# A change to a kernel

A Trainium2 kernel in Tile for eight cores. Each change is traced through the code before it is run; then its result is given, and at the end why.

## The inputs

From the reference program:

~~~python
kernel_name = 'mk_xattn_seq_d2_seqx_r2_5af85a'
~~~

The reference program's inputs, by name, type and shape, before any split over the cores:

~~~text
x: bfloat16 [16, 256, 512]
ctx_1024: bfloat16 [16, 256, 512]
L0_xattn_ln1_g: bfloat16 [512]
L0_xattn_ln1_b: bfloat16 [512]
L0_xattn_ln2_g: bfloat16 [512]
L0_xattn_ln2_b: bfloat16 [512]
L0_xattn_ln3_g: bfloat16 [512]
L0_xattn_ln3_b: bfloat16 [512]
L0_xattn_a1_wq: bfloat16 [512, 512]
L0_xattn_a1_wk: bfloat16 [512, 512]
L0_xattn_a1_wv: bfloat16 [512, 512]
L0_xattn_a1_wo: bfloat16 [512, 512]
L0_xattn_a1_bo: bfloat16 [512]
L0_xattn_a2_wq: bfloat16 [512, 512]
L0_xattn_a2_wk: bfloat16 [512, 512]
L0_xattn_a2_wv: bfloat16 [512, 512]
L0_xattn_a2_wo: bfloat16 [512, 512]
L0_xattn_a2_bo: bfloat16 [512]
L0_xattn_ff_w1: bfloat16 [512, 4096]
L0_xattn_ff_b1: bfloat16 [4096]
L0_xattn_ff_w2: bfloat16 [2048, 512]
L0_xattn_ff_b2: bfloat16 [512]
L0_xattn_d_q1: bfloat16 [1]
L0_xattn_d_k1: bfloat16 [1]
L0_xattn_d_v1: bfloat16 [1]
L0_xattn_d_w1: bfloat16 [1]
L0_xattn_d_q2: bfloat16 [1]
L0_xattn_d_k2: bfloat16 [1]
L0_xattn_d_v2: bfloat16 [1]
L0_xattn_d_w2: bfloat16 [1]
L1_xattn_ln1_w: bfloat16 [512]
L1_xattn_ln1_b: bfloat16 [512]
L1_xattn_ln2_w: bfloat16 [512]
L1_xattn_ln2_b: bfloat16 [512]
L1_xattn_Wq: bfloat16 [512, 512]
L1_xattn_bq: bfloat16 [512]
L1_xattn_Wk: bfloat16 [512, 512]
L1_xattn_bk: bfloat16 [512]
L1_xattn_Wv: bfloat16 [512, 512]
L1_xattn_bv: bfloat16 [512]
~~~

## The kernel

This version passes the check below.

~~~python
import concourse.tile as tile
from concourse import mybir
from concourse.masks import make_identity
from concourse.kernels.custom_comms.mesh import tile_mesh_allgather_device
F32 = mybir.dt.float32
BF = mybir.dt.bfloat16
F16 = mybir.dt.float16
I8 = mybir.dt.int8
I32 = mybir.dt.int32
A = mybir.AluOpType
AF = mybir.ActivationFunctionType
AX = mybir.AxisListType
D = 512
N = 256
NB = 2
SCALE0 = 32 ** -0.5
MAGIC = 1024.0
def input_shard_spec():
    s = ("core_a", "core_b", "hbm")
    return {"x": (s, None, None), "ctx_1024": (s, None, None)}
def kernel(tc, ins, outs):
    nc = tc.nc
    I = {k.replace("L0_xattn_", "a_").replace("L1_xattn_", "l_"): v for k, v in ins.items()}
    out = outs[0]
    with (
        tc.sbuf_pool(name="const", bufs=1) as cp,
        tc.sbuf_pool(name="work", bufs=2) as wp,
        tc.sbuf_pool(name="soft", bufs=3) as sp,
        tc.psum_pool(name="psS", bufs=2) as psS,
        tc.psum_pool(name="psM", bufs=2) as psM,
        tc.psum_pool(name="psA", bufs=1) as psA,
        tc.psum_pool(name="psT", bufs=1) as psT,
    ):
        def load_w(name, ncols=D, rows=D, tag=None):
            k = rows // 128
            t = cp.tile([128, k, ncols], BF, name=name, tag=tag or name)
            nc.sync.dma_start(out=t[:], in_=I[name][:, :].rearrange("(k p) n -> p k n", p=128))
            return t
        def kpn(ap):
            return ap.rearrange("(k p) n -> p k n", p=128)
        def load_T(ap, cols, name, tag=None):
            t = cp.tile([128, D // 128, cols], BF, name=name, tag=tag or name)
            nc.sync.dma_start_transpose(t[:], ap)
            return t
        x0 = [cp.tile([128, 2, D], BF, name=f"x0_{b}") for b in range(NB)]
        def load_x(b):
            nc.sync.dma_start(out=x0[b][:], in_=I["x"][b, :, :].rearrange("(t p) d -> p t d", p=128))
        early = ["a_ln1_g", "a_ln1_b"]
        rows = ["a_ln2_g", "a_ln2_b", "a_ln3_g", "a_ln3_b",
                "l_ln1_w", "l_ln1_b", "l_ln2_w", "l_ln2_b", "l_bq", "l_bk"]
        dn = ["a_d_q1", "a_d_k1", "a_d_v1", "a_d_w1", "a_d_q2", "a_d_k2", "a_d_v2", "a_d_w2"]
        prow0 = cp.tile([8, 128], BF, name="prow0")
        prow = cp.tile([72, 128], BF, name="prow")
        drow = cp.tile([1, 8], BF, name="drow")
        small = []
        for i, nme in enumerate(early):
            small.append((prow0[4 * i:4 * i + 4, :], I[nme][:].rearrange("(c p) -> c p", p=128)))
        for i, nme in enumerate(dn):
            small.append((drow[0:1, i:i + 1], I[nme][None, :]))
        bc = {}
        for nme in ("a_a1_bo", "a_a2_bo", "a_ff_b2", "l_bv"):
            bc[nme] = cp.tile([128, D], BF, name="bc_" + nme)
        small.append((bc["a_a1_bo"][:], I["a_a1_bo"][None, :].to_broadcast([128, D])))
        for i, nme in enumerate(rows):
            small.append((prow[4 * i:4 * i + 4, :], I[nme][:].rearrange("(c p) -> c p", p=128)))
        small.append((prow[40:72, :], I["a_ff_b1"][:].rearrange("(c p) -> c p", p=128)))
        for nme in ("a_a2_bo", "a_ff_b2", "l_bv"):
            small.append((bc[nme][:], I[nme][None, :].to_broadcast([128, D])))
        small.reverse()
        def load_small(n):
            for _ in range(n):
                dst, src = small.pop()
                nc.sync.dma_start(out=dst, in_=src)
        ident = cp.tile([128, 128], BF, name="ident")
        make_identity(nc, ident[:])
        load_x(0)
        load_small(10)
        wq1 = load_w("a_a1_wq")
        load_x(1)
        wk1 = load_w("a_a1_wk")
        load_small(1)
        wv1 = load_w("a_a1_wv")
        load_small(4)
        ctxT = load_T(I["ctx_1024"][:, :, :].rearrange("b n d -> (b n) d"), NB * N, "ctxT")
        load_small(2)
        wk2 = load_w("a_a2_wk")
        load_small(2)
        wv2 = load_w("a_a2_wv")
        load_small(2)
        wo1 = load_w("a_a1_wo")
        load_small(2)
        wq2 = load_w("a_a2_wq")
        load_small(len(small))
        wkL = cp.tile([128, 4, D], BF, name="wkL")
        wvL = cp.tile([128, 4, D], BF, name="wvL")
        ctx0 = [cp.tile([128, 2, D], BF, name=f"ctx_{b}") for b in range(NB)]
        def load_ctx(b):
            nc.sync.dma_start(out=ctx0[b][:], in_=I["ctx_1024"][b, :, :].rearrange("(t p) d -> p t d", p=128))
        def load_w1(w1, c, kk):
            nc.sync.dma_start(out=w1[kk][:, :, c], in_=kpn(I["a_ff_w1"][256 * kk:256 * kk + 256, c]))
        def load_w2(w2, i):
            nc.sync.dma_start(out=w2[i][:], in_=kpn(I["a_ff_w2"][512 * i:512 * i + 512, :]))
        def late_loads(wo2, w1, w2):
            late = [lambda: load_ctx(0),
                    lambda: nc.sync.dma_start_transpose(wkL[:], I["l_Wk"][:, :]),
                    lambda: nc.sync.dma_start_transpose(wvL[:], I["l_Wv"][:, :]),
                    lambda: load_ctx(1),
                    lambda: nc.sync.dma_start(out=wo2[:], in_=kpn(I["a_a2_wo"][:, :]))]
            for k in range(4):
                for i in (1, 0):
                    c = slice(2048 * i + 512 * k, 2048 * i + 512 * k + 512)
                    late.append(lambda c=c: (load_w1(w1, c, 0), load_w1(w1, c, 1)))
            for i in range(4):
                late.append(lambda i=i: load_w2(w2, i))
            return late
        ones1 = cp.tile([1, 128], BF, name="ones1")
        nc.vector.memset(ones1[:], 1.0)
        m1024 = cp.tile([128, 1], BF, name="m1024")
        nc.vector.memset(m1024[:], -MAGIC)
        mhalf = cp.tile([128, 2], F32, name="mhalf")
        nc.vector.memset(mhalf[:], -0.5)
        epsc = cp.tile([128, 2], F32, name="epsc")
        nc.vector.memset(epsc[:], 1e-5)
        pc0_ps = psT.tile([128, 8], BF, name="tp")
        nc.tensor.transpose(pc0_ps[:], prow0[:], ident[0:8, 0:8])
        pc0 = cp.tile([128, 8], F32, name="pc0")
        nc.vector.tensor_copy(pc0[:], pc0_ps[:])
        pc = cp.tile([128, 72], F32, name="pc")
        col = {nme: pc0[:, 4 * i:4 * i + 4] for i, nme in enumerate(early)}
        col.update({nme: pc[:, 4 * i:4 * i + 4] for i, nme in enumerate(rows)})
        b1 = pc[:, 40:72]
        def late_params():
            pc_ps = psT.tile([128, 72], BF, name="tp")
            nc.tensor.transpose(pc_ps[:], prow[:], ident[0:72, 0:72])
            nc.vector.tensor_copy(pc[:], pc_ps[:])
        dps = psM.tile([128, 8], F32, name="mm")
        nc.tensor.matmul(dps[:], ones1[:], drow[:], start=True, stop=True)
        dd = cp.tile([128, 8], F32, name="dd")
        nc.vector.tensor_copy(dd[:], dps[:])
        dinv = cp.tile([128, 8], F32, name="dinv")
        nc.vector.reciprocal(dinv[:], dd[:])
        sc = cp.tile([128, 2], F32, name="sc")
        nsc = cp.tile([128, 2], F32, name="nsc")
        dwv = cp.tile([128, 2], F32, name="dwv")
        for i in range(2):
            o = 4 * i
            nc.vector.tensor_scalar(sc[:, i:i + 1], dd[:, o:o + 1], dd[:, o + 1:o + 2], SCALE0, A.mult, A.mult)
            nc.vector.tensor_scalar(nsc[:, i:i + 1], sc[:, i:i + 1], -1.0, None, A.mult)
            nc.vector.tensor_scalar(dwv[:, i:i + 1], dd[:, o + 2:o + 3], dd[:, o + 3:o + 4], None, A.mult)
        fl = cp.tile([128, 8], F32, name="fl")
        for i in range(2):
            nc.vector.tensor_scalar(fl[:, 2 * i:2 * i + 1], sc[:, i:i + 1], nsc[:, i:i + 1], 32.0 * 128 * 128, A.max, A.mult)
            nc.vector.tensor_scalar(fl[:, 2 * i:2 * i + 1], fl[:, 2 * i:2 * i + 1], 60.0, None, A.is_le)
            nc.vector.tensor_scalar(fl[:, 2 * i + 1:2 * i + 2], dd[:, 4 * i + 3:4 * i + 4], 254.5, 1.0, A.mult, A.is_ge)
        nc.vector.tensor_tensor(fl[:, 4:6], fl[:, 0:2], fl[:, 2:4], A.mult)
        fi = cp.tile([128, 1], I32, name="fi")
        nc.vector.tensor_tensor(fi[:], fl[:, 4:5], fl[:, 5:6], A.mult)
        def sreg(name, ap):
            r = nc.scalar.alloc_register(name)
            nc.scalar.reg_load(r, ap.bitcast(I32))
            return r
        rsc = [sreg(f"rsc{i}", sc[0:1, i:i + 1]) for i in range(2)]
        def ln_T(xt, g, bb, name, hT=None):
            st = wp.tile([128, 2, 6], F32, name="st")
            mv = wp.tile([128, 2, 2], F32, name="mv")
            rs = wp.tile([128, 2], F32, name="rs")
            for t in range(2):
                nc.vector.bn_stats(st[:, t, :], xt[:, t, :])
            for t in range(2):
                nc.vector.bn_aggr(mv[:, t, :], st[:, t, :])
            nc.gpsimd.tensor_tensor(rs[:], mv[:, :, 1], epsc[:], A.add)
            nc.gpsimd.tensor_tensor(rs[:], rs[:], mhalf[:], A.pow)
            hn = wp.tile([128, 2, D], BF, name="hn")
            for t in range(2):
                nc.vector.tensor_scalar(hn[:, t, :], xt[:, t, :], mv[:, t, 0:1], rs[:, t:t + 1], A.subtract, A.mult)
            ps = psT.tile([128, 4, N], BF, name="tp")
            if hT is None:
                hT = wp.tile([128, 4, N], BF, name=name, tag="hT", bufs=2)
            for c in range(4):
                for t in range(2):
                    nc.tensor.transpose(ps[:, c, t * 128:(t + 1) * 128], hn[:, t, c * 128:(c + 1) * 128], ident[:])
            for c in range(4):
                nc.vector.tensor_scalar(hT[:, c, :], ps[:, c, :], g[:, c:c + 1], bb[:, c:c + 1], A.mult, A.add)
            return hT
        def proj_T(hT, w, evac):
            for m2 in range(2):
                ps = psM.tile([128, 2, N], F32, name="mm")
                for mm in range(2):
                    m = 2 * m2 + mm
                    for k in range(4):
                        nc.tensor.matmul(ps[:, mm, :], w[:, k, m * 128:(m + 1) * 128], hT[:, k, :],
                                         start=(k == 0), stop=(k == 3))
                evac(m2, ps)
        def proj_N(hT, w, evac):
            for t in range(2):
                ps = psM.tile([128, D], F32, name="mm")
                for k in range(4):
                    nc.tensor.matmul(ps[:], hT[:, k, t * 128:(t + 1) * 128], w[:, k, :],
                                     start=(k == 0), stop=(k == 3))
                evac(t, ps)
        def quant_to(dst, dcol, eng):
            def f(i, ps):
                q8 = wp.tile([128, 512], I8, name="q8", bufs=4)
                src = ps[:] if len(ps.shape) == 2 else ps[:].rearrange("p a b -> p (a b)")
                if eng == "v":
                    nc.vector.tensor_scalar(q8[:], src, dinv[:, dcol:dcol + 1], None, A.mult)
                else:
                    nc.scalar.activation(q8[:], src, AF.Copy, scale=dinv[:, dcol:dcol + 1])
                last_copy[0] = nc.gpsimd.tensor_copy(dst(i), q8[:])
            return f
        last_copy = [None]
        last_act = [None]
        def q_proj(hT, w, dcol, name, eng):
            qT = wp.tile([128, 4, N], BF, name=name, tag=name[0] + "T", bufs=3 if name[0] == "q" else 4)
            proj_T(hT, w, quant_to(lambda i: qT[:, 2 * i:2 * i + 2, :].rearrange("p a b -> p (a b)"), dcol, eng))
            return qT
        def v_proj(hT, w, dcol, name, eng):
            v = wp.tile([128, 2, D], BF, name=name, tag="v", bufs=4)
            proj_N(hT, w, quant_to(lambda i: v[:, i, :], dcol, eng))
            cps = psA.tile([128, 4], F32, name="ao")
            for g in range(4):
                for kt in range(2):
                    nc.tensor.matmul(cps[:, g:g + 1], v[:, kt, g * 128:(g + 1) * 128], m1024[:],
                                     start=(kt == 0), stop=(kt == 1))
            cb = wp.tile([128, 4], F32, name=name + "cb")
            nc.vector.tensor_copy(cb[:], cps[:])
            return v, cb
        def attn0(qT, kT, v, cb, li, fast, late, flush=False):
            aoT = wp.tile([128, 4, N], BF, name="aoT")
            for g in range(4):
                e = sp.tile([128, 2, 4, N], BF if fast else F16, name="e", bufs=3)
                sums = sp.tile([128, 2, 4], F32, name="sums")
                r = sp.tile([128, 2, 4], F32, name="r")
                for pr in range(2):
                    S = psS.tile([128, 2, 2, N], F32, name="S")
                    for qt in range(2):
                        for j in range(2):
                            ro = 32 * (2 * pr + j)
                            nc.tensor.matmul(S[:, j, qt, :], qT[ro:ro + 32, g, qt * 128:(qt + 1) * 128],
                                             kT[ro:ro + 32, g, :], start=True, stop=True)
                    if not fast:
                        mx = sp.tile([128, 2, 2], F32, name="mx")
                        nm = sp.tile([128, 2, 2], F32, name="nm")
                        nc.vector.tensor_reduce(mx[:], S[:], AX.X, A.max)
                        nc.vector.tensor_scalar(nm[:], mx[:], nsc[:, li:li + 1], None, A.mult)
                    for j in range(2):
                        for qt in range(2):
                            h = 2 * pr + j
                            if fast:
                                last_act[0] = nc.scalar.activation(e[:, qt, h, :], S[:, j, qt, :], AF.Exp, scale=rsc[li],
                                                                   accum_out=sums[:, qt, h:h + 1])
                            else:
                                last_act[0] = nc.scalar.activation(e[:, qt, h, :], S[:, j, qt, :], AF.Exp, bias=nm[:, j, qt:qt + 1],
                                                     scale=sc[:, li:li + 1], accum_out=sums[:, qt, h:h + 1])
                nc.vector.tensor_scalar(r[:], sums[:], dd[:, 4 * li + 3:4 * li + 4], None, A.mult)
                nc.vector.reciprocal(r[:], r[:])
                P = sp.tile([128, 2, 4, N], F16, name="P", bufs=3)
                PT = sp.tile([128, 8, N], F16, name="PT", bufs=3)
                for qt in range(2):
                    for h in range(4):
                        nc.vector.tensor_scalar(P[:, qt, h, :], e[:, qt, h, :], r[:, qt, h:h + 1], MAGIC, A.mult, A.add)
                    flat = P[:, qt, :, :].rearrange("p a b -> p (a b)")
                    if not fast:
                        nc.vector.tensor_scalar(flat, flat, MAGIC + 255.0, MAGIC, A.min, A.max)
                    tr = nc.sync.dma_start_transpose(PT[:, :, qt * 128:(qt + 1) * 128], flat)
                    if late and qt == 1:
                        with tc.issue_after(tr.ins):
                            late.pop(0)()
                            while flush and g == 3 and late:
                                late.pop(0)()
                ao = psA.tile([128, N], F32, name="ao")
                for kt in range(2):
                    for h in range(4):
                        nc.tensor.matmul(ao[32 * h:32 * h + 32, :], v[:, kt, g * 128 + 32 * h:g * 128 + 32 * h + 32],
                                         PT[:, 2 * h + kt, :], start=(kt == 0), stop=(kt == 1),
                                         tile_position=(0, 32 * h))
                nc.vector.tensor_scalar(aoT[:, g, :], ao[:], cb[:, g:g + 1], dwv[:, li:li + 1], A.add, A.mult)
            return aoT
        def bias_res(xt, bname, xb):
            for t in range(2):
                nc.gpsimd.tensor_tensor(xb[:, t, :], xt[:, t, :], bc[bname][:], A.add)
            return xb
        def o_proj(aoT, wo, x1):
            proj_N(aoT, wo, lambda t, ps: nc.vector.tensor_tensor(x1[:, t, :], ps[:], x1[:, t, :], A.add))
        def ffn_up(hT, b, w1):
            act = [sp.tile([128, 8, N], BF, name=f"act{b}{i}", tag="eP"[b], bufs=3) for i in range(2)]
            for hc in range(16):
                ps = psM.tile([128, 2, N], F32, name="mm")
                for s in (1, 0):
                    for k in range(4):
                        o = s * 2048 + hc * 128
                        nc.tensor.matmul(ps[:, s, :], w1[k // 2][:, k % 2, o:o + 128], hT[:, k, :],
                                         start=(k == 0), stop=(k == 3))
                gl = wp.tile([128, N], BF, name="gl", tag="q8", bufs=4)
                with tc.issue_after(last_act[0].ins):
                    ga = nc.scalar.activation(gl[:], ps[:, 1, :], AF.Gelu, bias=b1[:, 16 + hc:17 + hc])
                nc.vector.scalar_tensor_tensor(act[hc // 8][:, hc % 8, :], ps[:, 0, :], b1[:, hc:hc + 1], gl[:], A.add, A.mult)
            last_act[0] = ga
            return act
        def ffn_down(act, x3, w2):
            for t in range(2):
                ps = psM.tile([128, D], F32, name="mm")
                for hc in range(16):
                    nc.tensor.matmul(ps[:], act[hc // 8][:, hc % 8, t * 128:(t + 1) * 128], w2[hc // 4][:, hc % 4, :],
                                     start=(hc == 0), stop=(hc == 15))
                nc.vector.tensor_tensor(x3[:, t, :], ps[:], x3[:, t, :], A.add)
        def qk_L(hT, w, bcol, name, qT=None):
            if qT is None:
                qT = wp.tile([128, 4, N], BF, name=name, tag=name[0] + "T", bufs=3 if name[0] == "q" else 4)
            def ev(i, ps):
                for mm in range(2):
                    m = 2 * i + mm
                    nc.scalar.activation(qT[:, m, :], ps[:, mm, :], AF.Identity, bias=bcol[:, m:m + 1])
            proj_T(hT, w, ev)
            return qT
        def v_L(hT, v):
            proj_N(hT, wvL, lambda t, ps: nc.scalar.activation(v[:, t, :], ps[:], AF.Copy))
            return v
        def attnL(qT, kT, v, xb, mine):
            for cc in range(2):
                o = psA.tile([128, 2, 4, 64], F32, name="ao")
                sums = sp.tile([128, 2, 4], F32, name="sumsL")
                r = sp.tile([128, 2, 4], F32, name="rL")
                for ci in range(2):
                    c = 2 * cc + ci
                    S = psS.tile([128, 2, 2, N], F32, name="S")
                    for qt in range(2):
                        for j in range(2):
                            ro = 64 * j
                            nc.tensor.matmul(S[:, j, qt, :], qT[ro:ro + 64, c, qt * 128:(qt + 1) * 128],
                                             kT[ro:ro + 64, c, :], start=True, stop=True)
                    mx = sp.tile([128, 2, 2], F32, name="mx")
                    nm = sp.tile([128, 2, 2], F32, name="nm")
                    nc.vector.tensor_reduce(mx[:], S[:], AX.X, A.max)
                    nc.vector.tensor_scalar(nm[:], mx[:], -0.125, None, A.mult)
                    e = sp.tile([128, 2, 2, N], BF, name="eL", tag="PT", bufs=3)
                    for j in range(2):
                        for qt in range(2):
                            with tc.issue_after(last_act[0].ins):
                                nc.scalar.activation(e[:, qt, j, :], S[:, j, qt, :], AF.Exp, bias=nm[:, j, qt:qt + 1],
                                                     scale=0.125, accum_out=sums[:, qt, 2 * ci + j:2 * ci + j + 1])
                    tp = psT.tile([128, 2, 2, N], BF, name="tp")
                    for j in range(2):
                        for kt in range(2):
                            for qt in range(2):
                                nc.tensor.transpose(tp[:, j, kt, qt * 128:(qt + 1) * 128],
                                                    e[:, qt, j, kt * 128:(kt + 1) * 128], ident[:])
                    eT = sp.tile([128, 2, 2, N], BF, name="eT", tag="e", bufs=3)
                    nc.scalar.activation(eT[:].rearrange("p a b c -> p (a b c)"),
                                         tp[:].rearrange("p a b c -> p (a b c)"), AF.Copy)
                    for qt in range(2):
                        for j in range(2):
                            for kt in range(2):
                                h = 2 * c + j
                                nc.tensor.matmul(o[:, qt, 2 * ci + j, :], eT[:, j, kt, qt * 128:(qt + 1) * 128],
                                                 v[:, kt, h * 64:(h + 1) * 64], start=(kt == 0), stop=(kt == 1))
                nc.vector.reciprocal(r[:], sums[:])
                on = sp.tile([128, 2, 4, 64], F32, name="on", tag="P", bufs=3)
                nc.vector.tensor_tensor(on[:], o[:], r[:].unsqueeze(3).to_broadcast([128, 2, 4, 64]), A.mult)
                hs = slice(256 * cc, 256 * cc + 256)
                eng = nc.vector if cc else nc.gpsimd
                eng.tensor_tensor(mine[:, :, hs], on[:].rearrange("p q h d -> p q (h d)"), xb[:, :, hs], A.add)
        def pre1(hT, eng):
            qT = q_proj(hT, wq1, 0, "q1T", "v")
            kT = q_proj(hT, wk1, 1, "k1T", eng)
            v, cb = v_proj(hT, wv1, 2, "v1", eng)
            return qT, kT, v, cb
        def ln1(b):
            return ln_T(x0[b], col["a_ln1_g"], col["a_ln1_b"], "h1T")
        def kv2(b):
            hT = ctxT[:, :, b * N:(b + 1) * N]
            kT = q_proj(hT, wk2, 5, "k2T", "v")
            v, cb = v_proj(hT, wv2, 6, "v2", "a")
            return kT, v, cb
        def kvL(b):
            hT = ln_T(ctx0[b], col["l_ln2_w"], col["l_ln2_b"], "hcT")
            qk_L(hT, wkL, col["l_bk"], "kLT", kl[b][0])
            v_L(hT, kl[b][1])
        a1 = [None] * 2
        p1 = [None] * 2
        k2 = [None] * 2
        kl = [(cp.tile([128, 4, N], BF, name=f"kLT{b}"), cp.tile([128, 2, D], BF, name=f"vL{b}")) for b in range(NB)]
        q2 = [None] * 2
        x1 = [None] * 2
        a2 = [None] * 2
        x2 = [cp.tile([128, 2, D], F32, name=f"x2_{b}") for b in range(NB)]
        def post1(b):
            x1[b] = wp.tile([128, 2, D], F32, name="x1")
            with tc.issue_after(last_copy[0].ins):
                bias_res(x0[b], "a_a1_bo", x1[b])
            o_proj(a1[b], wo1, x1[b])
            hT = ln_T(x1[b], col["a_ln2_g"], col["a_ln2_b"], "h2T")
            q2[b] = q_proj(hT, wq2, 4, "q2T", "v")
        def post2(b, wo2):
            bias_res(x1[b], "a_a2_bo", x2[b])
            o_proj(a2[b], wo2, x2[b])
            ln_T(x2[b], col["a_ln3_g"], col["a_ln3_b"], "h3T", h3[b])
        h3 = [cp.tile([128, 4, N], BF, name=f"h3T{b}") for b in range(NB)]
        h1 = ln1(0)
        flag = nc.values_load(fi[0:1, 0:1], min_val=0, max_val=1)
        def gather(b, mine):
            every = cp.tile([128, 8, 2 * D], BF, name=f"every{b}", tag=f"big{b}")
            tile_mesh_allgather_device(tc, every[:], mine[:].rearrange("p t d -> p (t d)"), "R p f -> S p R f",
                                       replica_groups=[list(range(8))])
            for t in range(2):
                nc.sync.dma_start(
                    out=out[:, :, :].rearrange("(r b) (t p) d -> p r (b t) d", r=8, t=2)[:, :, 2 * b + t, :],
                    in_=every[:].rearrange("p r (t d) -> p r t d", t=2)[:, :, t, :])
        def preL(b, wqL):
            hT = ln_T(x2[b], col["l_ln1_w"], col["l_ln1_b"], "hLT")
            bias_res(x2[b], "l_bv", x2[b])
            return qk_L(hT, wqL, col["l_bq"], "qLT")
        def arm(fast):
            wo2 = cp.tile([128, 4, D], BF, name="wo2")
            w1 = [cp.tile([128, 2, 4096], BF, name=f"w1_{i}", tag=f"big{i}") for i in range(2)]
            w2 = [cp.tile([128, 4, D], BF, name=f"w2_{i}") for i in range(4)]
            rest = late_loads(wo2, w1, w2)
            p1[0] = pre1(h1, "a")
            a1[0] = attn0(*p1[0], 0, fast, rest)
            p1[1] = pre1(ln1(1), "v")
            late_params()
            k2[0] = kv2(0)
            post1(0)
            a1[1] = attn0(*p1[1], 0, fast, rest)
            k2[1] = kv2(1)
            post1(1)
            a2[0] = attn0(q2[0], *k2[0], 1, fast, rest)
            kvL(0)
            post2(0, wo2)
            a2[1] = attn0(q2[1], *k2[1], 1, fast, rest, flush=True)
            post2(1, wo2)
            act = [None] * 2
            bias_res(x2[0], "a_ff_b2", x2[0])
            act[0] = ffn_up(h3[0], 0, w1)
            kvL(1)
            wqL = cp.tile([128, 4, D], BF, name="wqL", tag="wo2")
            nc.sync.dma_start_transpose(wqL[:], I["l_Wq"][:, :])
            ffn_down(act[0], x2[0], w2)
            bias_res(x2[1], "a_ff_b2", x2[1])
            qL = preL(0, wqL)
            act[1] = ffn_up(h3[1], 1, w1)
            mine = [wp.tile([128, 2, D], BF, name=f"mine{b}", tag="x1") for b in range(NB)]
            attnL(qL, *kl[0], x2[0], mine[0])
            ffn_down(act[1], x2[1], w2)
            gather(0, mine[0])
            qL = preL(1, wqL)
            attnL(qL, *kl[1], x2[1], mine[1])
            gather(1, mine[1])
        with tc.If(flag == 1) as cmp:
            arm(True)
        with cmp.Else():
            arm(False)
~~~

## The check

Each version is built for the chip and then run in the instruction-level simulator with its race detector on. The run must end, and the outputs must be finite and agree with the reference within bounds. A version can fail by a data race, a semaphore race, a deadlock, NaN or inf, wrong values, a read of memory that it has not written, or a refusal by the build. The simulator fills memory that was never written with NaN and refuses most reads of bytes that still belong to an earlier tile. Tile gives a tile its slot at its first write; tiles of one tag take their slots in the order in which the code first writes them, while other ready work may be reordered; a deadlock over slots is found when the kernel is built.

## Change 1, to the kernel above

~~~diff
--- before.py
+++ after.py
@@ -75,6 +75,9 @@
         make_identity(nc, ident[:])
         load_x(0)
         load_small(10)
+        warm = psM.tile([128, 4, 128], F32, name="mm")
+        for i in range(48):
+            nc.tensor.matmul(warm[:, i % 4, :], ident[:], ident[:], start=True, stop=True)
         wq1 = load_w("a_a1_wq")
         load_x(1)
         wk1 = load_w("a_a1_wk")
@@ -96,8 +99,8 @@
         ctx0 = [cp.tile([128, 2, D], BF, name=f"ctx_{b}") for b in range(NB)]
         def load_ctx(b):
             nc.sync.dma_start(out=ctx0[b][:], in_=I["ctx_1024"][b, :, :].rearrange("(t p) d -> p t d", p=128))
-        def load_w1(w1, c, kk):
-            nc.sync.dma_start(out=w1[kk][:, :, c], in_=kpn(I["a_ff_w1"][256 * kk:256 * kk + 256, c]))
+        def load_w1(w1, c, k):
+            nc.sync.dma_start(out=w1[k][:, c], in_=I["a_ff_w1"][128 * k:128 * k + 128, c])
         def load_w2(w2, i):
             nc.sync.dma_start(out=w2[i][:], in_=kpn(I["a_ff_w2"][512 * i:512 * i + 512, :]))
         def late_loads(wo2, w1, w2):
@@ -106,10 +109,11 @@
                     lambda: nc.sync.dma_start_transpose(wvL[:], I["l_Wv"][:, :]),
                     lambda: load_ctx(1),
                     lambda: nc.sync.dma_start(out=wo2[:], in_=kpn(I["a_a2_wo"][:, :]))]
-            for k in range(4):
+            for half in range(2):
                 for i in (1, 0):
-                    c = slice(2048 * i + 512 * k, 2048 * i + 512 * k + 512)
-                    late.append(lambda c=c: (load_w1(w1, c, 0), load_w1(w1, c, 1)))
+                    c = slice(2048 * i + 1024 * half, 2048 * i + 1024 * half + 1024)
+                    for kk in (0, 2):
+                        late.append(lambda c=c, kk=kk: (load_w1(w1, c, kk), load_w1(w1, c, kk + 1)))
             for i in range(4):
                 late.append(lambda i=i: load_w2(w2, i))
             return late
@@ -191,24 +195,25 @@
                         nc.tensor.matmul(ps[:, mm, :], w[:, k, m * 128:(m + 1) * 128], hT[:, k, :],
                                          start=(k == 0), stop=(k == 3))
                 evac(m2, ps)
-        def proj_N(hT, w, evac):
+        def proj_N(hT, w, evac, ks=(0, 1, 2, 3)):
             for t in range(2):
                 ps = psM.tile([128, D], F32, name="mm")
-                for k in range(4):
+                for k in ks:
                     nc.tensor.matmul(ps[:], hT[:, k, t * 128:(t + 1) * 128], w[:, k, :],
-                                     start=(k == 0), stop=(k == 3))
+                                     start=(k == ks[0]), stop=(k == ks[3]))
                 evac(t, ps)
         def quant_to(dst, dcol, eng):
             def f(i, ps):
                 q8 = wp.tile([128, 512], I8, name="q8", bufs=4)
                 src = ps[:] if len(ps.shape) == 2 else ps[:].rearrange("p a b -> p (a b)")
                 if eng == "v":
-                    nc.vector.tensor_scalar(q8[:], src, dinv[:, dcol:dcol + 1], None, A.mult)
+                    first_q[0] = nc.vector.tensor_scalar(q8[:], src, dinv[:, dcol:dcol + 1], None, A.mult)
                 else:
                     nc.scalar.activation(q8[:], src, AF.Copy, scale=dinv[:, dcol:dcol + 1])
                 last_copy[0] = nc.gpsimd.tensor_copy(dst(i), q8[:])
             return f
         last_copy = [None]
+        first_q = [None]
         last_act = [None]
         def q_proj(hT, w, dcol, name, eng):
             qT = wp.tile([128, 4, N], BF, name=name, tag=name[0] + "T", bufs=3 if name[0] == "q" else 4)
@@ -258,7 +263,8 @@
                 PT = sp.tile([128, 8, N], F16, name="PT", bufs=3)
                 for qt in range(2):
                     for h in range(4):
-                        nc.vector.tensor_scalar(P[:, qt, h, :], e[:, qt, h, :], r[:, qt, h:h + 1], MAGIC, A.mult, A.add)
+                        eng = nc.gpsimd if h == 3 else nc.vector
+                        eng.tensor_scalar(P[:, qt, h, :], e[:, qt, h, :], r[:, qt, h:h + 1], MAGIC, A.mult, A.add)
                     flat = P[:, qt, :, :].rearrange("p a b -> p (a b)")
                     if not fast:
                         nc.vector.tensor_scalar(flat, flat, MAGIC + 255.0, MAGIC, A.min, A.max)
@@ -281,7 +287,7 @@
                 nc.gpsimd.tensor_tensor(xb[:, t, :], xt[:, t, :], bc[bname][:], A.add)
             return xb
         def o_proj(aoT, wo, x1):
-            proj_N(aoT, wo, lambda t, ps: nc.vector.tensor_tensor(x1[:, t, :], ps[:], x1[:, t, :], A.add))
+            proj_N(aoT, wo, lambda t, ps: nc.vector.tensor_tensor(x1[:, t, :], ps[:], x1[:, t, :], A.add), (3, 2, 1, 0))
         def ffn_up(hT, b, w1):
             act = [sp.tile([128, 8, N], BF, name=f"act{b}{i}", tag="eP"[b], bufs=3) for i in range(2)]
             for hc in range(16):
@@ -289,7 +295,7 @@
                 for s in (1, 0):
                     for k in range(4):
                         o = s * 2048 + hc * 128
-                        nc.tensor.matmul(ps[:, s, :], w1[k // 2][:, k % 2, o:o + 128], hT[:, k, :],
+                        nc.tensor.matmul(ps[:, s, :], w1[k][:, o:o + 128], hT[:, k, :],
                                          start=(k == 0), stop=(k == 3))
                 gl = wp.tile([128, N], BF, name="gl", tag="q8", bufs=4)
                 with tc.issue_after(last_act[0].ins):
@@ -304,62 +310,87 @@
                     nc.tensor.matmul(ps[:], act[hc // 8][:, hc % 8, t * 128:(t + 1) * 128], w2[hc // 4][:, hc % 4, :],
                                      start=(hc == 0), stop=(hc == 15))
                 nc.vector.tensor_tensor(x3[:, t, :], ps[:], x3[:, t, :], A.add)
-        def qk_L(hT, w, bcol, name, qT=None):
-            if qT is None:
-                qT = wp.tile([128, 4, N], BF, name=name, tag=name[0] + "T", bufs=3 if name[0] == "q" else 4)
+        def k_L(hT, kT):
             def ev(i, ps):
                 for mm in range(2):
                     m = 2 * i + mm
-                    nc.scalar.activation(qT[:, m, :], ps[:, mm, :], AF.Identity, bias=bcol[:, m:m + 1])
-            proj_T(hT, w, ev)
+                    nc.scalar.activation(kT[:, m, :], ps[:, mm, :], AF.Identity, bias=col["l_bk"][:, m:m + 1])
+            proj_T(hT, wkL, ev)
+        def q_L(x, t, wqL):
+            st = wp.tile([128, 6], F32, name="stL")
+            mv = wp.tile([128, 2], F32, name="mvL")
+            rs = wp.tile([128, 1], F32, name="rsL")
+            nc.vector.bn_stats(st[:], x[:, t, :])
+            nc.vector.bn_aggr(mv[:], st[:])
+            nc.gpsimd.tensor_tensor(rs[:], mv[:, 1:2], epsc[:, 0:1], A.add)
+            nc.gpsimd.tensor_tensor(rs[:], rs[:], mhalf[:, 0:1], A.pow)
+            hn = wp.tile([128, D], BF, name="hnL", tag="hn")
+            nc.vector.tensor_scalar(hn[:], x[:, t, :], mv[:, 0:1], rs[:], A.subtract, A.mult)
+            ps = psT.tile([128, 4, 128], BF, name="tp")
+            for c in range(4):
+                nc.tensor.transpose(ps[:, c, :], hn[:, c * 128:(c + 1) * 128], ident[:])
+            hT = wp.tile([128, 4, 128], BF, name="hLT", tag="hT", bufs=2)
+            g, bb = col["l_ln1_w"], col["l_ln1_b"]
+            for c in range(4):
+                nc.vector.tensor_scalar(hT[:, c, :], ps[:, c, :], g[:, c:c + 1], bb[:, c:c + 1], A.mult, A.add)
+            nc.gpsimd.tensor_tensor(x[:, t, :], x[:, t, :], bc["l_bv"][:], A.add)
+            qT = wp.tile([128, 4, 128], BF, name="qLT", tag="qT", bufs=3)
+            pq = psM.tile([128, 4, 128], F32, name="mm")
+            for m in range(4):
+                for k in range(4):
+                    nc.tensor.matmul(pq[:, m, :], wqL[:, k, m * 128:(m + 1) * 128], hT[:, k, :],
+                                     start=(k == 0), stop=(k == 3))
+            for m in range(4):
+                nc.scalar.activation(qT[:, m, :], pq[:, m, :], AF.Identity, bias=col["l_bq"][:, m:m + 1])
             return qT
         def v_L(hT, v):
             proj_N(hT, wvL, lambda t, ps: nc.scalar.activation(v[:, t, :], ps[:], AF.Copy))
             return v
-        def attnL(qT, kT, v, xb, mine):
+        def attnL(qT, kT, v, x, t, mine, done):
             for cc in range(2):
-                o = psA.tile([128, 2, 4, 64], F32, name="ao")
-                sums = sp.tile([128, 2, 4], F32, name="sumsL")
-                r = sp.tile([128, 2, 4], F32, name="rL")
+                S = psS.tile([128, 2, 2, N], F32, name="S")
                 for ci in range(2):
-                    c = 2 * cc + ci
-                    S = psS.tile([128, 2, 2, N], F32, name="S")
-                    for qt in range(2):
-                        for j in range(2):
-                            ro = 64 * j
-                            nc.tensor.matmul(S[:, j, qt, :], qT[ro:ro + 64, c, qt * 128:(qt + 1) * 128],
-                                             kT[ro:ro + 64, c, :], start=True, stop=True)
-                    mx = sp.tile([128, 2, 2], F32, name="mx")
-                    nm = sp.tile([128, 2, 2], F32, name="nm")
-                    nc.vector.tensor_reduce(mx[:], S[:], AX.X, A.max)
-                    nc.vector.tensor_scalar(nm[:], mx[:], -0.125, None, A.mult)
-                    e = sp.tile([128, 2, 2, N], BF, name="eL", tag="PT", bufs=3)
                     for j in range(2):
-                        for qt in range(2):
-                            with tc.issue_after(last_act[0].ins):
-                                nc.scalar.activation(e[:, qt, j, :], S[:, j, qt, :], AF.Exp, bias=nm[:, j, qt:qt + 1],
-                                                     scale=0.125, accum_out=sums[:, qt, 2 * ci + j:2 * ci + j + 1])
-                    tp = psT.tile([128, 2, 2, N], BF, name="tp")
+                        ro = 64 * j
+                        nc.tensor.matmul(S[:, j, ci, :], qT[ro:ro + 64, 2 * cc + ci, :],
+                                         kT[ro:ro + 64, 2 * cc + ci, :], start=True, stop=True)
+                mx = sp.tile([128, 2, 2], F32, name="mx")
+                nm = sp.tile([128, 2, 2], F32, name="nm")
+                sums = sp.tile([128, 2, 2], F32, name="sumsL")
+                r = sp.tile([128, 2, 2], F32, name="rL")
+                nc.vector.tensor_reduce(mx[:], S[:], AX.X, A.max)
+                nc.vector.tensor_scalar(nm[:], mx[:], -0.125, None, A.mult)
+                e = sp.tile([128, 2, 2, N], BF, name="eL", tag="PT", bufs=3)
+                for ci in range(2):
+                    for j in range(2):
+                        with tc.issue_after(last_act[0].ins):
+                            nc.scalar.activation(e[:, ci, j, :], S[:, j, ci, :], AF.Exp, bias=nm[:, j, ci:ci + 1],
+                                                 scale=0.125, accum_out=sums[:, ci, j:j + 1])
+                tp = psT.tile([128, 4, 2, 128], BF, name="tp")
+                for ci in range(2):
                     for j in range(2):
                         for kt in range(2):
-                            for qt in range(2):
-                                nc.tensor.transpose(tp[:, j, kt, qt * 128:(qt + 1) * 128],
-                                                    e[:, qt, j, kt * 128:(kt + 1) * 128], ident[:])
-                    eT = sp.tile([128, 2, 2, N], BF, name="eT", tag="e", bufs=3)
-                    nc.scalar.activation(eT[:].rearrange("p a b c -> p (a b c)"),
-                                         tp[:].rearrange("p a b c -> p (a b c)"), AF.Copy)
-                    for qt in range(2):
-                        for j in range(2):
-                            for kt in range(2):
-                                h = 2 * c + j
-                                nc.tensor.matmul(o[:, qt, 2 * ci + j, :], eT[:, j, kt, qt * 128:(qt + 1) * 128],
-                                                 v[:, kt, h * 64:(h + 1) * 64], start=(kt == 0), stop=(kt == 1))
+                            nc.tensor.transpose(tp[:, 2 * ci + j, kt, :], e[:, ci, j, kt * 128:(kt + 1) * 128], ident[:])
+                eT = sp.tile([128, 4, 2, 128], BF, name="eT", tag="e", bufs=3)
+                for ci in range(2):
+                    src = tp[:, 2 * ci:2 * ci + 2, :, :].rearrange("p a b c -> p (a b c)")
+                    dst = eT[:, 2 * ci:2 * ci + 2, :, :].rearrange("p a b c -> p (a b c)")
+                    if ci:
+                        nc.vector.tensor_copy(dst, src)
+                    else:
+                        nc.scalar.activation(dst, src, AF.Copy)
+                o = psA.tile([128, 4, 64], F32, name="ao")
+                for hh in range(4):
+                    for kt in range(2):
+                        h = 4 * cc + hh
+                        nc.tensor.matmul(o[:, hh, :], eT[:, hh, kt, :], v[:, kt, h * 64:(h + 1) * 64],
+                                         start=(kt == 0), stop=(kt == 1))
                 nc.vector.reciprocal(r[:], sums[:])
-                on = sp.tile([128, 2, 4, 64], F32, name="on", tag="P", bufs=3)
-                nc.vector.tensor_tensor(on[:], o[:], r[:].unsqueeze(3).to_broadcast([128, 2, 4, 64]), A.mult)
+                on = sp.tile([128, 4, 64], F32, name="on", tag="P", bufs=3)
+                nc.vector.tensor_tensor(on[:], o[:], r[:].rearrange("p a b -> p (a b)").unsqueeze(2).to_broadcast([128, 4, 64]), A.mult)
                 hs = slice(256 * cc, 256 * cc + 256)
-                eng = nc.vector if cc else nc.gpsimd
-                eng.tensor_tensor(mine[:, :, hs], on[:].rearrange("p q h d -> p q (h d)"), xb[:, :, hs], A.add)
+                nc.vector.tensor_tensor(mine[:, hs], on[:].rearrange("p h d -> p (h d)"), x[:, t, hs], A.add)
+                done(cc)
         def pre1(hT, eng):
             qT = q_proj(hT, wq1, 0, "q1T", "v")
             kT = q_proj(hT, wk1, 1, "k1T", eng)
@@ -374,7 +405,7 @@
             return kT, v, cb
         def kvL(b):
             hT = ln_T(ctx0[b], col["l_ln2_w"], col["l_ln2_b"], "hcT")
-            qk_L(hT, wkL, col["l_bk"], "kLT", kl[b][0])
+            k_L(hT, kl[b][0])
             v_L(hT, kl[b][1])
         a1 = [None] * 2
         p1 = [None] * 2
@@ -398,26 +429,33 @@
         h3 = [cp.tile([128, 4, N], BF, name=f"h3T{b}") for b in range(NB)]
         h1 = ln1(0)
         flag = nc.values_load(fi[0:1, 0:1], min_val=0, max_val=1)
-        def gather(b, mine):
-            every = cp.tile([128, 8, 2 * D], BF, name=f"every{b}", tag=f"big{b}")
-            tile_mesh_allgather_device(tc, every[:], mine[:].rearrange("p t d -> p (t d)"), "R p f -> S p R f",
-                                       replica_groups=[list(range(8))])
-            for t in range(2):
-                nc.sync.dma_start(
-                    out=out[:, :, :].rearrange("(r b) (t p) d -> p r (b t) d", r=8, t=2)[:, :, 2 * b + t, :],
-                    in_=every[:].rearrange("p r (t d) -> p r t d", t=2)[:, :, t, :])
-        def preL(b, wqL):
-            hT = ln_T(x2[b], col["l_ln1_w"], col["l_ln1_b"], "hLT")
-            bias_res(x2[b], "l_bv", x2[b])
-            return qk_L(hT, wqL, col["l_bq"], "qLT")
+        def gather(b, t, mine, every, cols):
+            tile_mesh_allgather_device(tc, every[:], mine, "R p f -> S p R f", replica_groups=[list(range(8))])
+            nc.sync.dma_start(
+                out=out[:, :, :].rearrange("(r b) (t p) d -> p r (b t) d", r=8, t=2)[:, :, 2 * b + t, cols],
+                in_=every[:])
+        def lastL(b, t, qT):
+            mine = wp.tile([128, D], BF, name=f"mine{b}{t}", tag="x1")
+            i = 2 * b + t
+            if i < 3:
+                every = cp.tile([128, 8, D], BF, name=f"every{i}", tag=f"big{i}")
+                attnL(qT, *kl[b], x2[b], t, mine,
+                      lambda cc: gather(b, t, mine[:], every, slice(0, D)) if cc else None)
+            else:
+                every = [cp.tile([128, 8, 256], BF, name=f"every{i}{cc}", tag=("big3", "ctx_0")[cc]) for cc in range(2)]
+                attnL(qT, *kl[b], x2[b], t, mine,
+                      lambda cc: gather(b, t, mine[:, 256 * cc:256 * cc + 256], every[cc], slice(256 * cc, 256 * cc + 256)))
         def arm(fast):
             wo2 = cp.tile([128, 4, D], BF, name="wo2")
-            w1 = [cp.tile([128, 2, 4096], BF, name=f"w1_{i}", tag=f"big{i}") for i in range(2)]
+            w1 = [cp.tile([128, 4096], BF, name=f"w1_{i}", tag=f"big{i}") for i in range(4)]
             w2 = [cp.tile([128, 4, D], BF, name=f"w2_{i}") for i in range(4)]
             rest = late_loads(wo2, w1, w2)
             p1[0] = pre1(h1, "a")
+            q_done = first_q[0]
             a1[0] = attn0(*p1[0], 0, fast, rest)
-            p1[1] = pre1(ln1(1), "v")
+            with tc.issue_after(q_done.ins):
+                h11 = ln1(1)
+            p1[1] = pre1(h11, "v")
             late_params()
             k2[0] = kv2(0)
             post1(0)
@@ -425,27 +463,25 @@
             k2[1] = kv2(1)
             post1(1)
             a2[0] = attn0(q2[0], *k2[0], 1, fast, rest)
-            kvL(0)
             post2(0, wo2)
             a2[1] = attn0(q2[1], *k2[1], 1, fast, rest, flush=True)
             post2(1, wo2)
+            kvL(0)
+            kvL(1)
             act = [None] * 2
             bias_res(x2[0], "a_ff_b2", x2[0])
             act[0] = ffn_up(h3[0], 0, w1)
-            kvL(1)
             wqL = cp.tile([128, 4, D], BF, name="wqL", tag="wo2")
             nc.sync.dma_start_transpose(wqL[:], I["l_Wq"][:, :])
             ffn_down(act[0], x2[0], w2)
             bias_res(x2[1], "a_ff_b2", x2[1])
-            qL = preL(0, wqL)
             act[1] = ffn_up(h3[1], 1, w1)
-            mine = [wp.tile([128, 2, D], BF, name=f"mine{b}", tag="x1") for b in range(NB)]
-            attnL(qL, *kl[0], x2[0], mine[0])
+            qL = [q_L(x2[0], t, wqL) for t in range(2)]
+            lastL(0, 0, qL[0])
             ffn_down(act[1], x2[1], w2)
-            gather(0, mine[0])
-            qL = preL(1, wqL)
-            attnL(qL, *kl[1], x2[1], mine[1])
-            gather(1, mine[1])
+            lastL(0, 1, qL[1])
+            for t in range(2):
+                lastL(1, t, q_L(x2[1], t, wqL))
         with tc.If(flag == 1) as cmp:
             arm(True)
         with cmp.Else():
~~~

### Trace

**Step 1. The hunks, in order.**
- `warm`: a psM tile, tag "mm", [128, 4, 128] F32 = one bank, with 48 matmuls on `ident`.
- `load_w1`: one 128-row block per call, into four tiles.
- `late_loads`: eight w1 entries, 1024 columns each, two blocks per entry.
- `proj_N`: a contraction order `ks`.
- `quant_to`: `first_q[0]` records the vector quantisation.
- `attn0`: head 3's P goes to GpSimd.
- `o_proj`: order (3, 2, 1, 0).
- `ffn_up`: indexes `w1[k]`.
- `qk_L` becomes `k_L` and `q_L`; `attnL` handles one 128-row half (tags "hn", "tp", "hT", "qT", "mm", "S", "PT", "e", "P", "ao").
- `gather`/`lastL`: five gathers per arm; `every` tiles on tags big0 to big3 and "ctx_0".
- `arm`: four w1 tiles, `issue_after(q_done.ins)`, moved `kvL`, new tail order.

**Step 2. `warm`.** Each matmul has `start=True, stop=True`, bf16 in and F32 out, and 4·128·4 = 2048 bytes is one bank. `ident` is written by `make_identity` before it. Nothing reads `warm`, so its values cannot reach an output. All 48 writes come from TensorE with full rows, so there is no row-tile conflict. The slot frees after the last matmul.

**Step 3. w1 coverage.** half=0, i=1 gives columns 2048..3071 with kk=0 (blocks 0, 1) and kk=2 (blocks 2, 3). The last pair, half=1, i=0, covers 1024..2047. All 4096 columns of four blocks are written. The list is 5+8+4 = 17 entries; four `attn0` calls pop 16, and the last has `flush=True`, which drains the remainder. `ffn_up` reads `w1[k][:, o:o + 128]`, and block k holds rows 128k onward, matching `hT[:, k, :]`. The old `w1[k // 2][:, k % 2]` named the same rows.

**Step 4. `ks`.** For (3, 2, 1, 0), start falls at k=3 and stop at k=0, which are the first and last matmuls issued. The Trainium skill's PSUM page has the first matmul of a group clear the bits, and it does. Default calls keep start at 0 and stop at 3.

**Step 5. `q_done`.** In `pre1(h1, "a")` only q uses "v", so `first_q[0]` is q's second quantisation. It is traced before `ln1(1)`, and the edges run forward on the vector queue. Nothing in q's projection needs `ln1(1)`, so no cycle arises from it.

**Step 6. GpSimd P.** Its operands `e`, `r` and `P` are all SBUF, so the no-PSUM rule is kept. `r[:, qt, h:h + 1]` is a per-partition scalar, as before. Tile orders it against the following transpose or clamp, which reads all of `P[:, qt]`.

**Step 7. The new last attention.** `q_L` reads `x[:, t, :]` for statistics and `hn` before GpSimd adds `l_bv` in place; Tile tracks that order. `pq` is 2048 bytes, and its four groups finish one after another in separate columns.

In `attnL`, `S[:, j, ci, :]` lies at (2j+ci)·1024 bytes, so j=0 is in the first bank and j=1 in the second: row tiles 0 and 64 use different banks. `tp` is 4·2·128·2 = 2048 bytes. Heads 4cc+2ci+j match index 2ci+j in `eT`, `sums` and `r`. `mx[j, ci]` matches `nm[:, j, ci:ci + 1]`.

**Step 8. Slots within an arm.** `act[1]` holds two of three "P" slots until `ffn_down(act[1], ...)`. `lastL(0, 0)` runs first, but its two `on` tiles can take turns in the third. "qT" has three slots for two live `qLT`. The `mine` tiles follow `x1` in "x1", two slots, each freed after its gather. "hT" tiles are consumed one after another. No blockage appears here.

**Step 9. big0 to big3.** `w1` is made inside `arm`, and each arm has its own. Its last reader is `ffn_up(h3[1], 1, w1)`, which depends on no `every`. So `every0` to `every2` and `every30` can take slots after it, in the same arm.

**Step 10. "ctx_0".** Is this a tag already in use? `ctx0 = [cp.tile([128, 2, D], BF, name=f"ctx_{b}") ...]` has no `tag`. Names serve as tags in this kernel: `cps`, `ao` and `o` all carry name "ao" in psA, and the eight banks add up (psS 4, psM 2, psA 1, psT 1) only if they share. So `ctx0[0]` and `every31` share tag "ctx_0" in pool `cp`, which has `bufs=1`. The slot grows from 2 KiB to 4 KiB, a small growth.

**Step 11. When is that slot free?** `ctx0[0]` is created once, before `with tc.If(flag == 1)`. `arm(True)` writes it through `load_ctx(0)` and reads it in `kvL(0)`. `arm(False)`, traced in the Else, writes and reads the same tile object again. Tile's release of a tile depends on all its accessors, so it includes those in the Else arm.

In `arm(True)`, `lastL(1, 1, ...)` first writes `every31` at cc=1 and needs the one "ctx_0" slot. It waits for the release of `ctx0[0]`, which waits for accesses in the Else, which are placed after the whole If block. That block cannot be completed without `every31`. The wait closes on itself.

**Step 12. Does an existing line show otherwise?** `h1` is also made outside and read in both arms, but its tag "hT" has `bufs=2`: while it is held, later `hT` tiles use the other slot. "wo2" and "big" pair tiles that are both created inside `arm`. `kl`, `x2`, `h3`, `wkL` and `wvL` cross the arms but share with nobody. So no printed pairing has a one-slot tag held by a cross-arm tile. Whether the builder frees per branch is not shown by these lines; the release over all accessors speaks against it.

**Step 13. Remaining places.** The gather helper's internals are not printed. All `dma_start_transpose` calls in an arm, `wqL` last, feed the values that are gathered through `q_L`, so they finish before the same core sends.

**Step 14. Weighing.** Arithmetic, banks and coverage hold. The fault found is the slot of "ctx_0": `every31` inside the If arm needs a slot whose holder is still accessed in the Else arm. It does not depend on the schedule and should be met while the kernel is being built, as a deadlock over slots. The remaining doubt is whether release is computed per branch.

Verdict before the run: it deadlocks (chance of passing: 20 in 100).

### Result

The version was refused by the build.

~~~text
ValueError: Not enough space for pool "soft" with 36.5625 kb per partition, max_allocated=0 in MemoryType.SB. There was 35.625 kb per partition left
Pool allocated at kernel.py:34
~~~

## Trying a fix

The message says that pool "soft" needs 36.5625 KiB per partition and 35.625 are left: 960 bytes short. "soft" did not grow: "e", "P" and "PT" take 3 · 4 KiB each, and six small tags take 3 · 32 bytes each, as before. Its neighbours grew. `every31` is 8 · 256 · 2 = 4096 bytes in tag "ctx_0", whose tile was 2048, so "const" gains 2 KiB; "stL", "mvL" and "rsL" add 192 bytes to "work"; big0 to big3 total 32 KiB as before. Step 10 called that growth small. A repair can place `every31` in an existing 4 KiB slot. "w2_0" is one: made per arm, last read in `ffn_down(act[1], ...)`, before `lastL(1, 1, ...)`. It also removes the cross-arm pairing that step 11 feared. No other `every` outgrows its slot.

~~~diff
--- before.py
+++ after.py
@@ -443,5 +443,5 @@
                       lambda cc: gather(b, t, mine[:], every, slice(0, D)) if cc else None)
             else:
-                every = [cp.tile([128, 8, 256], BF, name=f"every{i}{cc}", tag=("big3", "ctx_0")[cc]) for cc in range(2)]
+                every = [cp.tile([128, 8, 256], BF, name=f"every{i}{cc}", tag=("big3", "w2_0")[cc]) for cc in range(2)]
                 attnL(qT, *kl[b], x2[b], t, mine,
                       lambda cc: gather(b, t, mine[:, 256 * cc:256 * cc + 256], every[cc], slice(256 * cc, 256 * cc + 256)))
~~~

"ctx_0" falls back to 2 KiB, so 37.625 KiB remain for the 36.5625 of "soft", 1.0625 to spare. "w2_0" stays at 4 KiB, and its weight tile is finished before `every31` is written in the same arm, so no slot should block. The build stopped before scheduling, so a fault in the five gathers, whose helper is not printed, or in the reordered tail may still be hidden. The count is firm; that remainder is the main risk. Chance of passing: 77 in 100.

The patched version passed the check.

The run confirms that placing `every31` in "w2_0" cures the shortage, and the five gathers and the reordered tail passed with it; the patched version was not run on a chip. It gives up no part of the change and adds no ordering line. `every31` now waits for the last reader of the "w2_0" weights, which comes earlier in the arm. Whether the "ctx_0" pairing would also have blocked was not tested alone.

## Why change 1 failed

The deciding rule comes from the code's pool rules: slots of a tag take its largest tile, SBUF tiles are padded, and all SBUF pools open at the same time must fit together. Before the change 37.8125 KiB was left for "soft", which is 1.25 to spare. What protected these lines was that the holder of "ctx_0" was its own largest tile.

On a chip. The build refuses this version, so no program exists and nothing reaches a chip.

The trace in hindsight. Step 10 had the cause in hand: "The slot grows from 2 KiB to 4 KiB, a small growth." It assumed that a small growth fits and never formed the total. Adding the printed shapes puts "const" at about 127.7 KiB and "work" at about 44.6 KiB after the change. Against the roughly 208 KiB that the Trainium skill's SBUF page calls usable, about 35.8 remains, already too little. The message's figure is 160 bytes lower still, which the printed tiles do not account for.

Step 1 listed the tags of the new last attention without `stL`, `mvL` and `rsL`, and no later step counted these three new "work" names.

Steps 11 and 12 foresaw a slot deadlock between the arms, and no run shows one. Step 14 took it for the fault and the verdict followed, but the build stopped earlier, at the space for the pools. The patched version lacks that sharing, since the "w2_0" tiles are made inside `arm`, so its pass does not settle the question.

Step 13's reason is false for the first gathers: batch 1's transposes do not feed batch 0's values. For `attn0`'s transposes of batch 1, the order before a write to `every0` comes through its "big0" slot, last read by `ffn_up(h3[1], 1, w1)`, whose `h3[1]` needs them.

To carry over. When a change puts a larger tile under an existing tag or adds tile names in a kernel that nearly fills SBUF, add up every SBUF pool open at the same time in bytes against the usable limit, because 2.1875 KiB was enough here. Before reusing a tag's slot, compare the new tile's bytes with the slot's present size.
